# A change to a kernel

A Trainium2 kernel in raw Bass. Each change is traced through the code before it is run; then its result is given, and at the end why.

## The inputs

From the reference program:

~~~python
kernel_name = 'mk_xattn_ffn_d1_seqx_r4_f7578e'
_drawn_inputs = setup_inputs
def setup_inputs(seed: int=0):
    np.random.seed(seed)
    _w = jnp.asarray
    def _rec_inputs():
        import jax
        import jax.numpy as jnp
        _rk = jax.random.key(seed)
        x = 7.22e-05 + 1 * jax.random.normal(jax.random.fold_in(_rk, 1), (4, 512, 512), jnp.float32)
        _lenS = 512 - jax.random.randint(jax.random.fold_in(_rk, 7), (4,), 0, max(1, 512 // 4) + 1, jnp.int32)
        _lenS2 = 512 - jax.random.randint(jax.random.fold_in(_rk, 8), (4,), 0, max(1, 512 // 4) + 1, jnp.int32)
        _ctx_2048P = jax.random.normal(jax.random.fold_in(_rk, 11), (4, 16, 512), jnp.float32)
        _ctx_2048c = jax.random.dirichlet(jax.random.fold_in(_rk, 511), 0.3 * jnp.ones((16,), jnp.float32), (4, 512))
        _ctx_2048t = jnp.einsum('bsk,bkd->bsd', _ctx_2048c, _ctx_2048P)
        _ctx_2048t = _ctx_2048t * jax.lax.rsqrt(jnp.mean(jnp.square(_ctx_2048t)) + 1e-12) * 0.953939
        ctx_2048 = 4.13588e-05 + 0.999923 * (_ctx_2048t + 0.3 * jax.random.normal(jax.random.fold_in(_rk, 611), (4, 512, 512), jnp.float32))
        return (x, ctx_2048)
    x, ctx_2048 = _rec_inputs()
    def _L0_xattn_setup():
        import jax, jax.numpy as jnp
        import numpy as np
        N_HEAD = 8
        ALPHA = 5.0
        EPS = 1e-12
        def _l2norm(x, axis):
            n = jnp.sqrt(jnp.sum(x * x, axis=axis, keepdims=True))
            return x / jnp.maximum(n, EPS)
        key = jax.random.key(seed)
        kq, kk, kv = jax.random.split(key, 3)
        B, D, T = (4, 256, 512)
        q = jax.random.normal(kq, (B, D, T), dtype=jnp.float32)
        k = jax.random.normal(kk, (B, D, T), dtype=jnp.float32)
        v = jax.random.normal(kv, (B, D, T), dtype=jnp.float32)
        return {'q': q, 'k': k, 'v': v}
    _L0_xattn_all = _L0_xattn_setup()
    _L0_xattn_in = {k: v for k, v in _L0_xattn_all.items() if k in ()}
    del _L0_xattn_all
    def _L0_ffn_setup():
        import jax, jax.numpy as jnp
        import numpy as np
        B, T, D, E, H = (4, 512, 512, 4, 2048)
        TOPK = 2
        CAPACITY_FACTOR = 1
        key = jax.random.key(seed)
        k0, k1, k2, k3 = jax.random.split(key, 4)
        x = jax.random.normal(k0, (B, T, D), dtype=jnp.float32)
        Wg = jax.random.normal(k1, (D, E), dtype=jnp.float32) * 0.02
        bg = jnp.zeros((E,), dtype=jnp.float32)
        W1 = jax.random.normal(k2, (E, D, H), dtype=jnp.float32) * (1.0 / np.sqrt(D))
        W2 = jax.random.normal(k3, (E, H, D), dtype=jnp.float32) * (1.0 / np.sqrt(H))
        return {'x': x, 'Wg': Wg, 'bg': bg, 'W1': W1, 'W2': W2}
    _L0_ffn_all = _L0_ffn_setup()
    _L0_ffn_in = {k: v for k, v in _L0_ffn_all.items() if k in ('Wg', 'bg', 'W1', 'W2')}
    del _L0_ffn_all
    return {'x': x, 'ctx_2048': ctx_2048, 'L0_ffn_Wg': _L0_ffn_in['Wg'], 'L0_ffn_bg': _L0_ffn_in['bg'], 'L0_ffn_W1': _L0_ffn_in['W1'], 'L0_ffn_W2': _L0_ffn_in['W2']}
def setup_inputs(seed=0):
    import zlib
    import numpy as np
    out = dict(_drawn_inputs(seed))
    spreads = {'L0_ffn_bg': (0.0, 0.1)}
    factors = {}
    for name, (base, spread) in spreads.items():
        noise = np.random.default_rng([zlib.crc32(name.encode()), seed]).standard_normal(out[name].shape)
        drawn = base * np.exp(spread * noise) if base else spread * noise
        out[name] = jnp.asarray(drawn.astype(out[name].dtype))
    for name, factor in factors.items():
        out[name] = (out[name] * factor).astype(out[name].dtype)
    return out
~~~

## The kernel

This version passes the check below. Parts that the changes do not touch are left out, as marked.

~~~python
from contextlib import ExitStack
import concourse.bass as bass
from concourse import mybir
F32 = mybir.dt.float32
F32R = mybir.dt.float32r
BF16 = mybir.dt.bfloat16
I32 = mybir.dt.int32
U32 = mybir.dt.uint32
ALU = mybir.AluOpType
ACT = mybir.ActivationFunctionType
AX_X = mybir.AxisListType.X
P = 128
B, S, D = 4, 512, 512
HEADS = 8
DH = S // HEADS
ALPHA = 5.0
NORM_EPS2 = 1e-24
LN_EPS = 1e-5
N_TOK = B * S
UNITS = N_TOK // P
TT = D // P
E, H = 4, 2048
CAP = N_TOK // E
ST = CAP // P
KD = D // P
MT = H // P
CHUNK_M = 2
CHUNKS = MT // CHUNK_M
RAW_BUFS, SPLIT_BUFS = 2, 4
AHEAD = 2
XT_AT = 8
CW = CHUNK_M * P
HALF = KD * CW
KEY_LO, KEY_RANGE, WAYS, ROUNDS = -32.0, 64.0, 32, 6
KEY_CLAMP = 16.64
KEY_OUT = -128.0
# ... lines 37 to 43 stand in the diff
REP = NARROW // 2
C_IDENT, C_BEFORE, C_ONES, C_BLOCK, C_IOTA = (P * n for n in range(5))
# ... lines 46 to 52 stand in the diff
def constants():
    import numpy as np
    c = np.zeros((P, C_ALL), np.float32)
    p = np.arange(P)
    c[:, C_IDENT:C_IDENT + P] = np.eye(P)
    c[:, C_BEFORE:C_BEFORE + P] = (p[:, None] < p[None, :]) - 1.0
    c[:, C_ONES:C_ONES + P] = 1
    c[:, C_BLOCK:C_BLOCK + P] = p[:, None] // WAYS == p[None, :] // WAYS
# ... lines 61 to 67 stand in the diff
    c[:, C_RESET:C_ALL] = np.arange(E * 2 * UNITS) % (2 * UNITS) != 0
    return c
def xattn_moe_kernel(nc, x, ctx_in, Wg, bg, W1, W2, consts, out):
    x_rows = x.rearrange("b s d -> (b s) d")
    c_rows = ctx_in.rearrange("b s d -> (b s) d")
    out_rows = out.rearrange("b s d -> (b s) d")
    x2n_dram = nc.dram_tensor("x2n_dram", (N_TOK, D), F32, kind="Internal").ap()
    with ExitStack() as stack:
        def sem(name):
            return stack.enter_context(nc.semaphore(name))
        def keep(name, shape, dt=F32):
            return stack.enter_context(nc.sbuf_tensor(name, shape, dt))
        cst = keep("cst", [P, C_ALL])
        wg = keep("wg", [P, KD, NARROW])
        wg_e = keep("wg_e", [P, KD, E])
        bgb = keep("bgb", [P, E])
        raw = [keep(f"raw{n}", [P, 2 * HALF]) for n in range(RAW_BUFS)]
        w_hi = [keep(f"w_hi{n}", [P, 2 * HALF], F32R) for n in range(SPLIT_BUFS)]
        w_lo = [keep(f"w_lo{n}", [P, 2 * HALF], F32R) for n in range(SPLIT_BUFS)]
        logits = keep("logits", [P, UNITS, E])
        cmp_a = keep("cmp_a", [P, UNITS, E, E])
        cmp_b = keep("cmp_b", [P, UNITS, E, E])
# ... lines 90 to 93 left out
        p_sel = keep("p_sel", [P, UNITS, E])
        key = keep("key", [P, UNITS, E])
        key_b = keep("key_b", [P, UNITS, E])
        other = keep("other", [P, UNITS, E])
        clamped = keep("clamped", [P, UNITS, E])
        key_w = keep("key_w", [P, UNITS, E, WAYS])
        thr = keep("thr", [P, 1])
        low = keep("low", [P, 1])
        count = keep("count", [P, 1])
        enough = keep("enough", [P, 1], BF16)
        junk = keep("junk", [P, N_TOK - SIGNS], BF16)
        junk_a = keep("junk_a", [P, SIGNS], BF16)
        excess = keep("excess", [P, 1])
        rest0 = keep("rest0", [P, 1])
        n_next = keep("n_next", [P, 1])
        low_new = keep("low_new", [P, 1])
        high = keep("high", [P, 1])
        lowpick = keep("lowpick", [P, 2, E])
        t_low = keep("t_low", [P, E])
        t_high = keep("t_high", [P, E])
        mask = keep("mask", [P, E, 2, UNITS], BF16)
        before_b = keep("before_b", [P, P], BF16)
        ones_b = keep("ones_b", [P, P], BF16)
# ... lines 117 to 125 stand in the diff
        slot = keep("slot", [P, E, UNITS])
# ... lines 127 to 133 stand in the diff
        ident = cst[:, C_IDENT:C_IDENT + P]
        with ExitStack() as phase:
            def att(name, shape, dt=F32):
                return phase.enter_context(nc.sbuf_tensor(name, shape, dt))
            x_all = att("x_all", [P, UNITS, D])
            c_sb = [att(f"c_sb{n}", [P, D]) for n in range(2)]
            c_sq = att("c_sq", [P, D])
            x_norm = att("x_norm", [P, D])
            x_sq = att("x_sq", [P, D])
            k_hl = [[att(f"k_hl{h}{n}", [P, D], F32R) for n in range(2)] for h in range(2)]
            q_f = att("q_f", [P, D])
            q_hh = [[att(f"q_hh{h}{n}", [P, D], F32R) for n in range(2)] for h in range(2)]
            q_lo = [att(f"q_lo{n}", [P, D], F32R) for n in range(2)]
            v_t = [att(f"v_t{n}", [P, TT, 4, DH]) for n in range(2)]
            prob = [[att(f"prob{h}{n}", [P, D]) for n in range(2)] for h in range(2)]
            o_sb = att("o_sb", [P, D])
            p_sum = att("p_sum", [P, D])
            p_inv = att("p_inv", [P, D])
            o_norm = att("o_norm", [P, D])
            x2n = [att(f"x2n{n}", [P, D]) for n in range(2)]
            x2n_t = att("x2n_t", [P, KD, P])
            stats = att("stats", [P, 6])
            mv = att("mv", [P, 2])
            var_e = att("var_e", [P, 1])
            rstd = att("rstd", [P, 1])
            pad = att("pad", [P, 1])
            pad2 = att("pad2", [P, 1])
            stats2 = att("stats2", [P, 6])
            mv2 = att("mv2", [P, 2])
            var2_e = att("var2_e", [P, 1])
            rstd2 = att("rstd2", [P, 1])
            ss = att("ss", [P, 16])
            ss_max = att("ss_max", [P, 16])
            rnorm = [att(f"rnorm{n}", [P, 2, TT, 2]) for n in range(2)]
            wide_q = att("wide_q", [P, TT, 2, DH])
            power = att("power", [P, 16])
        with ExitStack() as phase:
            def ffn(name, shape, dt=F32):
                return phase.enter_context(nc.sbuf_tensor(name, shape, dt))
            xt_hi = ffn("xt_hi", [P, 2, KD, CAP], F32R)
            xt_lo = ffn("xt_lo", [P, 2, KD, CAP], F32R)
            x_got = ffn("x_got", [P, ST, D])
            o_got = ffn("o_got", [P, ST, D])
# ... lines 177 to 183 stand in the diff
        bank_m = stack.enter_context(nc.psum_tensor("bank_m", [P, 512], F32))
        s_ps, o_ps = four, two
        four_flat = four[:, :, :].rearrange("p a t -> p (a t)")
        acc_ps, z_ps = four, two
        ident_in = sem("ident_in")
        cst_in = sem("cst_in")
        wg_in = sem("wg_in")
        bg_in = sem("bg_in")
        wg_done = sem("wg_done")
        bf_done = sem("bf_done")
        x_in = [sem(f"x_in{n}") for n in range(2)]
        c_in = [sem(f"c_in{n}") for n in range(2)]
        v_ones = sem("v_ones")
        power_set = sem("power_set")
        bn_done = sem("bn_done")
        mv_done = sem("mv_done")
        var_done = sem("var_done")
        rstd_done = sem("rstd_done")
        khi_done = sem("khi_done")
        k_half = sem("k_half")
        k_split = sem("k_split")
        xn_done = sem("xn_done")
# ... lines 206 to 241 left out
        step = sem("step")
# ... lines 243 to 254 left out
        pay_done = sem("pay_done")
        oh_done = sem("oh_done")
        found_ready = sem("found_ready")
        idx_done = sem("idx_done")
        prob_done = sem("prob_done")
# ... lines 260 to 266 left out
        x_gathered = [sem(f"x_gathered{t}") for t in range(ST)]
# ... lines 268 to 300 left out
        def _(sp):
# ... lines 302 to 318 left out
            sp.dma_start(cst[:, C_BEFORE:], consts[:, C_BEFORE:]).then_inc(cst_in, 16)
# ... lines 320 to 322 left out
            sp.dma_start(bgb[:, :], bg.rearrange("(a e) -> a e", a=1).broadcast_to([P, E])).then_inc(bg_in, 16)
# ... lines 324 to 363 left out
            sp.wait_ge(scattered, 16 * ST * E)
        @block.gpsimd
        def _(pool):
# ... lines 367 to 383 left out
            def key_remainders(u, prepared):
# ... lines 385 to 390 left out
                for h in range(2):
# ... lines 392 to 394 left out
                    nc.gpsimd.tensor_tensor(k_hl[h][u[1]][DH * (1 - h):DH * (2 - h), :], c_sb[u[1]][ch, :],
                                                   k_hl[h][u[1]][ch, :].bitcast(F32), ALU.subtract
# ... lines 397 to 422 left out
            def first_low(c):
                pool.wait_ge(whi_done, c + 1)
                nc.gpsimd.tensor_tensor(w_lo[c][:, :], raw[c][:, :], w_hi[c][:, :].bitcast(F32), ALU.subtract
# ... lines 426 to 436 left out
            def gather_x(e):
                pool.wait_ge(idx_done, e + 1)
                for t in range(ST):
                    nc.gpsimd.indirect_dma_start(
                        x_got[:, t, :], None, x2n_dram,
                        bass.IndirectOffsetOnAxis(idx_all[:, e, t:t + 1], 0),
                        bounds_check=N_TOK - 1, oob_is_err=False).then_inc(x_gathered[t], 16)
            gather_x(0)
            for e in range(E):
                if e + 1 < E:
                    pool.wait_ge(xt_ready, ST * (e + 1))
                    gather_x(e + 1)
                if e > 0:
                    pool.wait_ge(scattered, 16 * ST * e)
                for t in range(ST):
                    nc.gpsimd.indirect_dma_start(
                        o_got[:, t, :], None, out_rows,
                        bass.IndirectOffsetOnAxis(idx_all[:, e, t:t + 1], 0),
                        bounds_check=N_TOK - 1, oob_is_err=False).then_inc(o_gathered, 16)
                for t in range(ST):
                    pool.wait_ge(y_done, ST * (e + 1) + t + 1)
                    nc.gpsimd.indirect_dma_start(
                        out_rows, bass.IndirectOffsetOnAxis(idx_all[:, e, t:t + 1], 0), o_got[:, t, :], None,
                        bounds_check=N_TOK - 1, oob_is_err=False).then_inc(scattered, 16)
        @block.scalar
        def _(act):
# ... lines 463 to 561 left out
            for t in range(ST):
# ... lines 563 to 566 left out
            def expert(e, last):
                for m in range(MT):
# ... lines 569 to 572 left out
                    if m % CHUNK_M == 0:
# ... lines 574 to 576 left out
                        elif not last:
# ... lines 578 to 580 left out
        def _(dve):
            def statistics(u):
# ... lines 583 to 590 left out
                nc.vector.tensor_scalar(var_e[:, :], mv[:, 1:2], LN_EPS, None, ALU.add).then_inc(var_done, 1)
            def normalize(u):
                n = number(u)
                dve.wait_ge(rstd_done, n + 1)
                nc.vector.tensor_scalar(x_norm[:, :], x_all[:, bass.ds(n, 1), :].rearrange("p a d -> p (a d)"),
                                        mv[:, 0:1], rstd[:, 0:1], ALU.subtract, ALU.mult).then_inc(xn_done, 1)
            def sum_query_squares(u):
                n = number(u)
                dve.wait_ge(xsq_done, n + 1)
                nc.vector.tensor_reduce(ss[:, 8:16], x_sq[:, :].rearrange("p (g d) -> p g d", d=DH), AX_X,
                                        ALU.add).then_inc(ssq_done, 1)
# ... lines 602 to 604 left out
            def sum_key_squares(u):
                n = number(u)
                dve.wait_ge(csq_done, n + 1)
                nc.vector.tensor_reduce(ss[:, 0:8], c_sq[:, :].rearrange("p (g d) -> p g d", d=DH), AX_X,
                                        ALU.add).then_inc(ssk_done, 1)
# ... lines 610 to 612 left out
            def take_logits(u):
                n = number(u)
                dve.wait_ge(logit_ready, n + 1)
                nc.vector.tensor_tensor(logits[:, bass.ds(n, 1), :].rearrange("p a e -> p (a e)"),
                                        bank_t[:, 0:E], bgb[:, :], ALU.add).then_inc(logit_done, 1)
            def queries(u, follow, reused):
# ... lines 619 to 622 left out
                nc.vector.scalar_tensor_tensor(q_f[:, :], x_norm[:, :], ALPHA, bank_m[:, :], ALU.mult, ALU.mult
# ... lines 624 to 632 left out
                for h in range(2):
                    ch = slice(DH * h, DH * (h + 1))
                    last = nc.vector.tensor_tensor(q_lo[u[1]][ch, :], q_f[ch, :],
                                                   q_hh[h][u[1]][ch, :].bitcast(F32), ALU.subtract)
                last.then_inc(q_split, 1)
            def widen_queries(u):
                dve.wait_ge(rq_done, number(u) + 1)
                nc.vector.tensor_copy(wide_q[:, :, :, :], rnorm[u[1]][:, 1, :, :].unsqueeze(3)
                                      .broadcast_to([P, TT, 2, DH])).then_inc(wq_done, 1)
# ... lines 642 to 645 left out
            def residual(u):
# ... lines 647 to 650 left out
                nc.vector.tensor_tensor(o_norm[:, :], o_sb[:, :], p_inv[:, :], ALU.mult).then_inc(on_done, 1)
                dve.wait_ge(on_done, n + 1)
                nc.vector.tensor_tensor(xu, xu, o_norm[:, :], ALU.add).then_inc(x2_done, 1)
# ... lines 654 to 660 left out
                nc.vector.tensor_scalar(var2_e[:, :], mv2[:, 1:2], LN_EPS, None, ALU.add).then_inc(var2_done, 1)
            def normalize_x2(u, reused):
                n = number(u)
                xu = x_all[:, bass.ds(n, 1), :].rearrange("p a d -> p (a d)")
                dve.wait_ge(rstd2_done, n + 1)
                if reused:
                    dve.wait_ge(x2n_stored[u[1]], 16 * u[0])
                nc.vector.tensor_scalar(x2n[u[1]][:, :], xu, mv2[:, 0:1], rstd2[:, 0:1], ALU.subtract, ALU.mult
                                        ).then_inc(x2n_done, 1)
            statistics((0, 0))
            normalize((0, 0))
            statistics((0, 1))
            sum_query_squares((0, 0))
            widen_queries((0, 0))
            sum_key_squares((0, 0))
            queries((0, 0), (0, 1), False)
            dve.wait_ge(cst_in, 16)
            dve.wait_ge(bg_in, 16)
            dve.wait_ge(wg_in, 16)
            nc.vector.tensor_copy(wg[:, :, :].rearrange("p k (r e) -> p k r e", e=E),
                                  wg_e[:, :, :].unsqueeze(2).broadcast_to([P, KD, NARROW // E, E])
                                  ).then_inc(wg_done, 1)
# ... lines 683 to 688 stand in the diff
            def unit(u, behind, ahead):
                if behind:
                    invert_sums(before(u))
                if ahead:
                    sum_key_squares(after(u))
                    queries(after(u), after(after(u)) if ahead > 1 else None, True)
                if behind:
                    residual(before(u))
                if ahead > 1:
                    sum_query_squares(after(after(u)))
                if behind:
                    normalize_x2(before(u), behind > 2)
                if behind > 1:
                    take_logits(before(before(u)))
                if ahead > 2:
                    statistics(after(after(after(u))))
                if ahead > 1:
                    widen_queries(after(after(u)))
            run_units(dve, unit)
            end = (UNITS // 2 - 1, 1)
            done = [0]
            def put(ins):
                done[0] += 1
                ins.then_inc(step, 1)
            def link(ins):
                put(ins)
                dve.wait_ge(step, done[0])
            def keys_of(a, b):
                four_d = [P, b - a, E, E]
                l_j = logits[:, a:b, :].unsqueeze(2).broadcast_to(four_d)
                l_i = logits[:, a:b, :].unsqueeze(3).broadcast_to(four_d)
                tie = cst[:, C_TIE:C_TIE + E * E].rearrange("p (i j) -> p i j", i=E).unsqueeze(1).broadcast_to(four_d)
                offd = cst[:, C_OFFD:C_OFFD + E * E].rearrange("p (i j) -> p i j", i=E).unsqueeze(1).broadcast_to(four_d)
                put(nc.vector.tensor_tensor(cmp_a[:, a:b, :, :], l_j, l_i, ALU.is_gt))
                link(nc.vector.tensor_tensor(cmp_b[:, a:b, :, :], l_j, l_i, ALU.is_equal))
                link(nc.vector.tensor_tensor(cmp_b[:, a:b, :, :], cmp_b[:, a:b, :, :], tie, ALU.mult))
                link(nc.vector.tensor_tensor(cmp_a[:, a:b, :, :], cmp_a[:, a:b, :, :], cmp_b[:, a:b, :, :], ALU.add))
                link(nc.vector.tensor_reduce(rank[:, a:b, :], cmp_a[:, a:b, :, :], AX_X, ALU.add))
                link(nc.vector.scalar_tensor_tensor(al[:, a:b, :], rank[:, a:b, :], 1.5, logits[:, a:b, :],
                                                    ALU.is_lt, ALU.mult))
                put(nc.vector.tensor_scalar(key_b[:, a:b, :], rank[:, a:b, :], 1.5, KEY_OUT, ALU.is_ge, ALU.mult))
                link(nc.vector.tensor_tensor(cmp_b[:, a:b, :, :], al[:, a:b, :].unsqueeze(2).broadcast_to(four_d),
                                             offd, ALU.mult))
                link(nc.vector.tensor_reduce(other[:, a:b, :], cmp_b[:, a:b, :, :], AX_X, ALU.add))
                nc.vector.tensor_tensor(margin[:, a:b, :], logits[:, a:b, :], other[:, a:b, :], ALU.subtract
                                        ).then_inc(margin_done, 1)
                dve.wait_ge(margin_done, 1 if a == 0 else 2)
                link(nc.vector.tensor_scalar(clamped[:, a:b, :], margin[:, a:b, :], KEY_CLAMP, -KEY_CLAMP,
                                             ALU.min, ALU.max))
                link(nc.vector.tensor_tensor(key[:, a:b, :], clamped[:, a:b, :], key_b[:, a:b, :], ALU.add))
                nc.vector.tensor_copy(key_w[:, a:b, :, :], key[:, a:b, :].unsqueeze(3).broadcast_to([P, b - a, E, WAYS])
                                      ).then_inc(key_done, 1)
            dve.wait_ge(logit_done, EARLY)
            keys_of(0, EARLY)
            width = KEY_RANGE / WAYS
            put(nc.vector.memset(low[:, :], KEY_LO))
            nc.vector.tensor_scalar(thr[:, :], cst[:, C_KVEC:C_KVEC + 1], width, KEY_LO, ALU.mult, ALU.add
                                    ).then_inc(thr_done, 1)
            invert_sums(end)
            take_logits(before(end))
            residual(end)
            normalize_x2(end, True)
            early = EARLY * P
            dve.wait_ge(key_t, 1)
            dve.wait_ge(thr_done, 1)
            link(nc.vector.tensor_scalar(junk[:, 0:early - SIGNS], four_flat[:, SIGNS:early], thr[:, 0:1], None,
                                         ALU.is_ge, ALU.add, accum_out=count0[:, :]))
            dve.wait_ge(signs_done, 1)
            put(nc.vector.scalar_tensor_tensor(rest0[:, :], count0[:, :], -2.0, excess[:, :], ALU.mult, ALU.add))
# ... lines 758 to 763 stand in the diff
                    dve.wait_ge(key_t, 2)
                    link(nc.vector.tensor_scalar(junk[:, early - SIGNS:], four_flat[:, early:], thr[:, 0:1], None,
                                                 ALU.is_ge, ALU.add, accum_out=count[:, :]))
                else:
                    dve.wait_ge(thr_done, r + 1)
                    link(nc.vector.tensor_scalar(junk[:, :], four_flat[:, SIGNS:], thr[:, 0:1], None,
                                                 ALU.is_ge, ALU.add, accum_out=count[:, :]))
                dve.wait_ge(signs_done, r + 1)
                nc.vector.scalar_tensor_tensor(enough[:, :], count[:, :], 2.0, (excess if r else rest0)[:, :],
                                               ALU.mult, ALU.is_ge).then_inc(enough_done, 1)
                if r < ROUNDS - 2:
                    put(nc.vector.tensor_scalar(thr_base[:, :], cst[:, C_KVEC:C_KVEC + 1], width / WAYS,
                                                low[:, 0:1], ALU.mult, ALU.add))
                if r == 0:
                    dve.wait_ge(e_neg, 1)
                    link(nc.vector.tensor_scalar(p_exp[:, :, :], p_exp[:, :, :], 1.0, None, ALU.add))
# ... lines 780 to 789 stand in the diff
                if final:
                    put(nc.vector.tensor_scalar(n_next[:, :], n_enough, 1.0, None, ALU.add))
                    link(nc.vector.scalar_tensor_tensor(low_new[:, :], n_enough, width, low[:, :],
                                                        ALU.mult, ALU.add))
                    link(nc.vector.scalar_tensor_tensor(high[:, :], n_next[:, :], width, low[:, :],
                                                        ALU.mult, ALU.add))
                elif r < ROUNDS - 2:
                    nc.vector.scalar_tensor_tensor(thr[:, :], n_enough, width, thr_base[:, :],
                                                   ALU.mult, ALU.add).then_inc(thr_done, 1)
                    link(nc.vector.scalar_tensor_tensor(low[:, :], n_enough, width, low[:, :],
                                                        ALU.mult, ALU.add))
                    width /= WAYS
                else:
                    link(nc.vector.scalar_tensor_tensor(low[:, :], n_enough, width, low[:, :],
                                                        ALU.mult, ALU.add))
                    width /= WAYS
                    nc.vector.tensor_scalar(thr[:, :], cst[:, C_KVEC:C_KVEC + 1], width, low[:, 0:1],
                                            ALU.mult, ALU.add).then_inc(thr_done, 1)
            for n, end_of in enumerate((low_new, high)):
                nc.vector.tensor_scalar(lowpick[:, n, :], cst[:, C_PICK:C_PICK + E], end_of[:, 0:1], None, ALU.mult
                                        ).then_inc(pick_done, 1)
            dve.wait_ge(t_ready, 1)
            put(nc.vector.tensor_copy(t_low[:, :], bank_t[:, 0:E]))
            link(nc.vector.tensor_copy(t_high[:, :], bank_t[:, E:2 * E]))
            three_d = [P, E, UNITS]
            key_e = key[:, :, :].rearrange("p t e -> p e t")
            put(nc.vector.tensor_tensor(ge[:, :, :], key_e, t_low[:, :].unsqueeze(2).broadcast_to(three_d),
                                        ALU.is_ge))
            link(nc.vector.tensor_tensor(mask[:, :, 0, :], key_e, t_high[:, :].unsqueeze(2).broadcast_to(three_d),
                                         ALU.is_gt))
            nc.vector.tensor_tensor(mask[:, :, 1, :], ge[:, :, :], mask[:, :, 0, :], ALU.subtract
                                    ).then_inc(mask_done, 1)
            put(nc.vector.tensor_scalar(s_c[:, :, :], ge[:, :, :], -NO_SLOT, NO_SLOT, ALU.mult, ALU.add))
            dve.wait_ge(pre_ready, 1)
            flat = E * 2 * UNITS
            link(nc.vector.tensor_tensor_scan(scan[:, :], cst[:, C_RESET:C_RESET + flat], two[0][:, flat:2 * flat],
                                              0.0, ALU.mult, ALU.add))
            link(nc.vector.tensor_tensor(pre[:, :, :, :].rearrange("p e g t -> p (e g t)"), two[0][:, 0:flat],
                                         scan[:, :], ALU.add))
            link(nc.vector.tensor_tensor(pre[:, :, :, :], pre[:, :, :, :], mask[:, :, :, :], ALU.mult))
            link(nc.vector.tensor_tensor(slot[:, :, :], pre[:, :, 0, :], s_c[:, :, :], ALU.add))
            link(nc.vector.tensor_tensor(slot[:, :, :], slot[:, :, :], pre[:, :, 1, :], ALU.add))
            link(nc.vector.tensor_scalar(s_hi[:, :, :], slot[:, :, :], float(P), None, ALU.is_ge))
            for s in range(2, ST):
                link(nc.vector.scalar_tensor_tensor(s_hi[:, :, :], slot[:, :, :], float(s * P), s_hi[:, :, :],
                                                    ALU.is_ge, ALU.add))
            link(nc.vector.scalar_tensor_tensor(s_lo[:, :, :], s_hi[:, :, :], -float(P), slot[:, :, :],
                                                ALU.mult, ALU.add))
            dve.wait_ge(x2_stored, 16 * UNITS)
            for n in range(2):
                dve.wait_ge(x2n_stored[n], 16 * UNITS // 2)
            def one_hot(e, a, b):
                shape = [P, b - a, P]
                nc.vector.tensor_tensor(onehot[e % 2][:, a:b, :],
# ... lines 844 to 873 stand in the diff
                dve.wait_ge(whi_done, n + 1)
                nc.vector.tensor_tensor(w_lo[c % SPLIT_BUFS][:, :], raw[c % RAW_BUFS][:, :],
                                        w_hi[c % SPLIT_BUFS][:, :].bitcast(F32), ALU.subtract
                                        ).then_inc(wlo_done, 1)
            def split_tokens(e, t, parity):
                g = ST * e + t
                bank = (bank_t, bank_m)[t % 2][:, :].rearrange("p (a k t) -> p a k t", a=1, k=KD)
                hi = xt_hi[:, bass.ds(parity, 1), :, t * P:(t + 1) * P]
                lo = xt_lo[:, bass.ds(parity, 1), :, t * P:(t + 1) * P]
                dve.wait_ge(xt_ready, g + 1)
                nc.vector.tensor_copy(hi, bank).then_inc(xthi_done, 1)
                dve.wait_ge(xthi_done, g + 1)
                nc.vector.tensor_tensor(lo, bank, hi.bitcast(F32), ALU.subtract).then_inc(xt_split, 1)
            for t in range(ST):
                dve.wait_ge(xthi_done, t + 1)
                nc.vector.tensor_tensor(xt_lo[:, 0, :, t * P:(t + 1) * P],
                                        (bank_t, bank_m)[t % 2][:, :].rearrange("p (k t) -> p k t", k=KD),
                                        xt_hi[:, 0, :, t * P:(t + 1) * P].bitcast(F32), ALU.subtract
                                        ).then_inc(xt_split, 1)
            dve.wait_ge(found_ready, 2)
            one_hot(3, 0, UNITS)
            slots_of(2)
            slots_of(3)
            nc.vector.memset(credit[:, :], 0.0).then_inc(y_done, ST)
            def expert(e, last):
                for m in range(MT):
                    dve.wait_ge(gelu_done, MT * e + m + 1)
                    nc.vector.tensor_tensor(h_lo[m % 2][:, :], h_f[m % 2][:, :], h_hi[m % 2][:, :].bitcast(F32),
                                            ALU.subtract).then_inc(h_split, 1)
                    if m % CHUNK_M == 0:
# ... lines 904 to 906 left out
                        elif not last:
                            split_lo(e + 1, c - CHUNKS)
                    if not last and XT_AT <= m < XT_AT + ST:
                        split_tokens(e + 1, m - XT_AT, (e + 1) % 2)
                dve.wait_ge(o_gathered, 16 * ST * (e + 1))
                for t in range(ST):
                    dve.wait_ge(acc_ready, ST * e + t + 1)
                    nc.vector.scalar_tensor_tensor(o_got[:, t, :], acc_ps[:, t, :], prob_all[:, bass.ds(e, 1), t],
                                                   o_got[:, t, :], ALU.mult, ALU.add).then_inc(y_done, 1)
            run_experts(dve, expert)
        @block.tensor
        def _(pe):
# ... lines 919 to 955 left out
                pe.wait_ge(x2n_done, number(u) + 1)
                for k in range(KD):
                    last = nc.tensor.transpose(bank_t[:, k * P:(k + 1) * P], x2n[u[1]][:, k * P:(k + 1) * P],
                                               ident)
                last.then_inc(x2t_ready, 1)
            def router_logits(u):
                pe.wait_ge(x2t_taken, number(u) + 1)
                for k in range(KD):
                    last = nc.tensor.matmul(bank_t[:, 0:NARROW], x2n_t[:, k, :], wg[:, k, :],
                                            start=(k == 0), stop=(k == KD - 1))
                last.then_inc(logit_ready, 1)
            pe.wait_ge(ident_in, 16)
            transpose_queries((0, 0))
            values((0, 0))
            spread_queries((0, 0))
            pe.wait_ge(q_done, 1)
            transpose_queries((0, 1))
            pe.wait_ge(q_split, 1)
            pe.wait_ge(q_twice, 1)
            pe.wait_ge(k_split, 1)
            scores((0, 0), 0, False)
            def unit(u, behind, ahead):
# ... lines 978 to 984 stand in the diff
                        pe.wait_ge(logit_done, n - 2)
                    else:
                        pe.wait_ge(csq_done, n + 1)
                    values(after(u))
                    spread_queries(after(u))
                pe.wait_ge(v_taken, n + 1)
                weighted_values(u, 0, behind > 0)
                scores(u, 2, True)
                if behind > 1:
                    if ahead:
                        pe.wait_ge(csq_done, n + 2)
                    else:
                        pe.wait_ge(logit_done, n - 2)
                    transpose_x2(before(before(u)))
                weighted_values(u, 1)
                scores(u, 3, True)
                if behind > 1:
                    router_logits(before(before(u)))
                weighted_values(u, 2)
                if ahead > 1:
                    pe.wait_ge(q_done, n + 2)
                    transpose_queries(after(after(u)))
# ... lines 1007 to 1014 left out
            def transpose_keys(a, b, part):
                pe.wait_ge(key_done, part)
                for t in range(a, b):
                    last = nc.tensor.transpose(four[:, t // 4, (t % 4) * P:(t % 4 + 1) * P],
                                               key_w[:, t, :, :].rearrange("p e w -> p (e w)"), ident)
                last.then_inc(key_t, 1)
            pe.wait_ge(logit_done, UNITS - 2)
            transpose_x2(before(end))
            router_logits(before(end))
            pe.wait_ge(exp_done, TT * UNITS)
            transpose_keys(0, EARLY, 1)
            pe.wait_ge(logit_done, UNITS - 1)
            transpose_x2(end)
            router_logits(end)
            transpose_keys(EARLY, UNITS, 2)
            for r in range(ROUNDS):
                pe.wait_ge(enough_done, r + 1)
                nc.tensor.matmul(bank_m[:, 0:1], block_b[:, :], enough[:, :], start=True, stop=True
                                 ).then_inc(n_ready, 1)
            pe.wait_ge(pick_done, 2)
            nc.tensor.matmul(bank_t[:, 0:2 * E], cst[:, C_ONES:C_ONES + P],
                             lowpick[:, :, :].rearrange("p n e -> p (n e)"), start=True, stop=True
                             ).then_inc(t_ready, 1)
            pe.wait_ge(mask_done, 1)
            flat = E * 2 * UNITS
            mask_flat = mask[:, :, :, :].rearrange("p e g t -> p (e g t)")
# ... lines 1041 to 1057 stand in the diff
                    last = nc.tensor.transpose(bank[:, k * P:(k + 1) * P], x_got[:, t, k * P:(k + 1) * P], ident)
                last.then_inc(xt_ready, 1)
            def up(e, m, parity):
                pe.wait_ge(wlo_done, CHUNKS * e + m // CHUNK_M + 1)
                c, z = (m // CHUNK_M) % SPLIT_BUFS, z_ps[m % 2]
                for k in range(KD):
                    w = slice(k * CW + (m % CHUNK_M) * P, k * CW + (m % CHUNK_M + 1) * P)
                    x_h = xt_hi[:, bass.ds(parity, 1), k, :].rearrange("p a t -> p (a t)")
                    x_l = xt_lo[:, bass.ds(parity, 1), k, :].rearrange("p a t -> p (a t)")
                    nc.tensor.matmul(z[:, :], w_hi[c][:, w], x_h, start=(k == 0), stop=False)
                    nc.tensor.matmul(z[:, :], w_hi[c][:, w], x_l, start=False, stop=False)
                    last = nc.tensor.matmul(z[:, :], w_lo[c][:, w], x_h, start=False, stop=(k == KD - 1))
                last.then_inc(z_ready, 1)
            def down(e, m):
                c = (m // CHUNK_M) % SPLIT_BUFS
                w = slice(HALF + (m % CHUNK_M) * D, HALF + (m % CHUNK_M + 1) * D)
                pe.wait_ge(h_split, MT * e + m + 1)
                for t in range(ST):
                    if m == 0:
                        pe.wait_ge(y_done, ST * e + t + 1)
                    h = slice(t * P, (t + 1) * P)
                    nc.tensor.matmul(acc_ps[:, t, :], h_hi[m % 2][:, h], w_hi[c][:, w],
                                     start=(m == 0), stop=False)
                    nc.tensor.matmul(acc_ps[:, t, :], h_hi[m % 2][:, h], w_lo[c][:, w], start=False, stop=False)
                    last = nc.tensor.matmul(acc_ps[:, t, :], h_lo[m % 2][:, h], w_hi[c][:, w], start=False,
                                            stop=(m == MT - 1))
                    if m == MT - 1:
                        last.then_inc(acc_ready, 1)
            find(0)
            find(1)
            for t in range(ST):
                pe.wait_ge(x_gathered[t], 16)
# ... lines 1090 to 1099 stand in the diff
                    if m < MT - 1:
                        up(e, m + 1, e % 2)
                    elif not last:
                        pe.wait_ge(xt_split, ST * (e + 2))
                        up(e + 1, 0, (e + 1) % 2)
                    down(e, m)
                    if not last and XT_AT <= m < XT_AT + ST:
                        pe.wait_ge(x_gathered[m - XT_AT], 16 * (e + 2))
                        pe.wait_ge(xt_split, ST * (e + 1) + m - XT_AT - 1)
                        transpose_tokens(m - XT_AT)
            run_experts(pe, expert)
_INS = ["x", "ctx_2048", "L0_ffn_Wg", "L0_ffn_bg", "L0_ffn_W1", "L0_ffn_W2"]
def kernel(**inputs):
    import concourse.bacc as bacc
    import numpy as np
    from concourse.bass_utils import run_bass_kernel_spmd
    nc = bacc.Bacc("TRN2", target_bir_lowering=False, num_devices=1)
    arrays, args = {}, []
    for name, a in [(n, np.ascontiguousarray(inputs[n])) for n in _INS] + [("consts", constants())]:
        arrays[f"in_{name}"] = a
        args.append(nc.dram_tensor(f"in_{name}", a.shape, F32, kind="ExternalInput").ap())
    out = nc.dram_tensor("out_0", (B, S, D), F32, kind="ExternalOutput").ap()
# ... lines 1122 to 1124 left out
~~~

## The check

Each version is built for the chip and then run in the instruction-level simulator with its race detector on. The run must end, and the outputs must be finite and agree with the reference within bounds. A version can fail by a data race, a semaphore race, a deadlock, NaN or inf, wrong values, a read of memory that it has not written, or a refusal by the build. The simulator fills memory that was never written with NaN and refuses most reads of bytes that still belong to an earlier tile.

## Change 1, to the kernel above

~~~diff
--- before.py
+++ after.py
@@ -37,7 +37,7 @@
 NO_SLOT = 4096.0
 SIGNS = 2 * CAP
 QUARTERS = 4
-PAY = 3
+PAY = 5
 NO_TOKEN = 2.0 * N_TOK
 EARLY = UNITS - 2
 NARROW = 64
@@ -46,7 +46,7 @@
 C_KVEC = 5 * P
 C_PICK = C_KVEC + 1
 C_TOK = C_PICK + E
-C_TIE = C_TOK + UNITS
+C_TIE = C_TOK + 2 * UNITS
 C_OFFD = C_TIE + E * E
 C_RESET = C_OFFD + E * E
 C_ALL = C_RESET + E * 2 * UNITS
@@ -61,7 +61,8 @@
     c[:, C_IOTA:C_IOTA + P] = p[None, :]
     c[:, C_KVEC] = p % WAYS + 1
     c[:, C_PICK:C_PICK + E] = p[:, None] == WAYS * np.arange(E)[None, :]
-    c[:, C_TOK:C_TOK + UNITS] = p[:, None] + P * np.arange(UNITS)[None, :] - NO_TOKEN
+    c[:, C_TOK:C_TOK + UNITS] = P * np.arange(UNITS)[None, :] - NO_TOKEN
+    c[:, C_TOK + UNITS:C_TIE] = p[:, None]
     i, j = np.divmod(np.arange(E * E), E)
     c[:, C_TIE:C_TIE + E * E] = j < i
     c[:, C_OFFD:C_OFFD + E * E] = j != i
@@ -117,9 +118,9 @@
         block_b = keep("block_b", [P, P], BF16)
         thr_base = keep("thr_base", [P, 1])
         count0 = keep("count0", [P, 1])
-        p_hi = keep("p_hi", [P, UNITS, E], F32R)
-        p_lo = keep("p_lo", [P, UNITS, E], F32R)
-        sel = keep("sel", [P, E, UNITS, ST])
+        p_rest = keep("p_rest", [P, UNITS, E])
+        parts = keep("parts", [P, E, UNITS, PAY], BF16)
+        sel = keep("sel", [P, E, UNITS, ST], BF16)
         ge = keep("ge", [P, E, UNITS])
         scan = keep("scan", [P, E * 2 * UNITS])
         pre = keep("pre", [P, E, 2, UNITS])
@@ -127,7 +128,8 @@
         s_hi = keep("s_hi", [P, E, UNITS])
         s_c = keep("s_c", [P, E, UNITS])
         s_lo = keep("s_lo", [P, E, UNITS])
-        pay = keep("pay", [P, E, UNITS, ST, PAY], F32R)
+        pay = keep("pay", [P, E, UNITS, ST, PAY], BF16)
+        row = keep("row", [P, E, ST])
         idx_all = keep("idx_all", [P, E, ST], U32)
         prob_all = keep("prob_all", [P, E, ST])
         credit = keep("credit", [P, 1])
@@ -177,7 +179,7 @@
             h_f = [ffn(f"h_f{n}", [P, CAP]) for n in range(2)]
             h_hi = [ffn(f"h_hi{n}", [P, CAP], F32R) for n in range(2)]
             h_lo = [ffn(f"h_lo{n}", [P, CAP], F32R) for n in range(2)]
-            onehot = [ffn(f"onehot{n}", [P, UNITS, P], F32R) for n in range(2)]
+            onehot = [ffn(f"onehot{n}", [P, UNITS, P], BF16) for n in range(2)]
         four = stack.enter_context(nc.psum_tensor("four", [P, 4, 512], F32))
         two = [stack.enter_context(nc.psum_tensor(f"two{n}", [P, 512], F32)) for n in range(2)]
         bank_t = stack.enter_context(nc.psum_tensor("bank_t", [P, 512], F32))
@@ -683,6 +685,9 @@
             nc.vector.tensor_copy(before_b[:, :], cst[:, C_BEFORE:C_BEFORE + P]).then_inc(bf_done, 1)
             nc.vector.tensor_copy(ones_b[:, :], cst[:, C_ONES:C_ONES + P]).then_inc(bf_done, 1)
             nc.vector.tensor_copy(block_b[:, :], cst[:, C_BLOCK:C_BLOCK + P]).then_inc(bf_done, 1)
+            for n in range(2):
+                nc.vector.tensor_copy(parts[:, :, :, n], cst[:, C_TOK + n * UNITS:C_TOK + (n + 1) * UNITS]
+                                      .unsqueeze(1).broadcast_to([P, E, UNITS])).then_inc(bf_done, 1)
             sum_query_squares((0, 1))
             statistics((1, 0))
             widen_queries((0, 1))
@@ -758,6 +763,8 @@
             take_logits(end)
             dve.wait_ge(logit_done, UNITS)
             keys_of(EARLY, UNITS)
+            def part(n):
+                return parts[:, :, :, n].rearrange("p e t -> p t e")
             for r in range(ROUNDS):
                 final = r == ROUNDS - 1
                 if r == 0:
@@ -780,10 +787,12 @@
                 elif r == 1:
                     link(nc.vector.reciprocal(p_sel[:, :, :], p_exp[:, :, :]))
                 elif r == 2:
-                    link(nc.vector.tensor_copy(p_hi[:, :, :], p_sel[:, :, :]))
+                    link(nc.vector.tensor_copy(part(2), p_sel[:, :, :]))
                 elif r == 3:
-                    put(nc.vector.tensor_tensor(p_lo[:, :, :], p_sel[:, :, :], p_hi[:, :, :].bitcast(F32),
-                                                ALU.subtract))
+                    link(nc.vector.tensor_tensor(p_rest[:, :, :], p_sel[:, :, :], part(2), ALU.subtract))
+                    link(nc.vector.tensor_copy(part(3), p_rest[:, :, :]))
+                elif r == 4:
+                    put(nc.vector.tensor_tensor(part(4), p_rest[:, :, :], part(3), ALU.subtract))
                 dve.wait_ge(step, done[0])
                 dve.wait_ge(n_ready, r + 1)
                 n_enough = bank_m[:, 0:1]
@@ -844,30 +853,29 @@
                                         cst[:, C_IOTA:C_IOTA + P].unsqueeze(1).broadcast_to(shape),
                                         s_lo[:, e, a:b].unsqueeze(2).broadcast_to(shape), ALU.is_equal
                                         ).then_inc(oh_done, 1)
-            def payload(a, b):
-                shape = [P, b - a, UNITS, ST]
-                link(nc.vector.tensor_tensor(sel[:, a:b, :, :], s_hi[:, a:b, :].unsqueeze(3).broadcast_to(shape),
-                                             cst[:, C_IOTA:C_IOTA + ST].unsqueeze(1).unsqueeze(1).broadcast_to(shape),
+            def payload(e):
+                shape = [P, UNITS, ST]
+                link(nc.vector.tensor_tensor(sel[:, e, :, :], s_hi[:, e, :].unsqueeze(2).broadcast_to(shape),
+                                             cst[:, C_IOTA:C_IOTA + ST].unsqueeze(1).broadcast_to(shape),
                                              ALU.is_equal))
-                tok = cst[:, C_TOK:C_TOK + UNITS].unsqueeze(1).unsqueeze(3).broadcast_to(shape)
-                hi, lo = (part[:, :, a:b].bitcast(F32).rearrange("p t e -> p e t").unsqueeze(3).broadcast_to(shape)
-                          for part in (p_hi, p_lo))
-                for n, what in enumerate((tok, hi, lo)):
-                    nc.vector.tensor_tensor(pay[:, a:b, :, :, n], sel[:, a:b, :, :], what, ALU.mult
-                                            ).then_inc(pay_done, 1)
+                nc.vector.tensor_tensor(pay[:, e, :, :, :], sel[:, e, :, :].unsqueeze(3).broadcast_to(shape + [PAY]),
+                                        parts[:, e, :, :].unsqueeze(2).broadcast_to(shape + [PAY]), ALU.mult
+                                        ).then_inc(pay_done, 1)
             def slots_of(e):
                 got = four[:, e, 0:ST * PAY].rearrange("p (s c) -> p s c", c=PAY)
                 dve.wait_ge(found_ready, e + 1)
-                nc.vector.tensor_scalar(idx_all[:, e, :], got[:, :, 0], NO_TOKEN, None, ALU.add).then_inc(idx_done, 1)
-                nc.vector.tensor_reduce(prob_all[:, e, :], got[:, :, 1:PAY], AX_X, ALU.add).then_inc(prob_done, 1)
-            payload(0, 1)
+                link(nc.vector.tensor_reduce(row[:, e, :], got[:, :, 0:2], AX_X, ALU.add))
+                nc.vector.tensor_scalar(idx_all[:, e, :], row[:, e, :], NO_TOKEN, None, ALU.add).then_inc(idx_done, 1)
+                nc.vector.tensor_reduce(prob_all[:, e, :], got[:, :, 2:PAY], AX_X, ALU.add).then_inc(prob_done, 1)
+            payload(0)
             for a in range(0, UNITS, UNITS // QUARTERS):
                 one_hot(0, a, a + UNITS // QUARTERS)
-            payload(1, E)
-            one_hot(1, 0, UNITS // 2)
+            payload(1)
             slots_of(0)
-            one_hot(1, UNITS // 2, UNITS)
+            one_hot(1, 0, UNITS)
+            payload(2)
             one_hot(2, 0, UNITS)
+            payload(3)
             slots_of(1)
             def split_lo(e, c):
                 n = CHUNKS * e + c
@@ -978,7 +986,7 @@
                 n = number(u)
                 if behind == 2:
                     pe.wait_ge(wg_done, 1)
-                    pe.wait_ge(bf_done, 3)
+                    pe.wait_ge(bf_done, 5)
                 scores(u, 1, behind > 0)
                 if ahead:
                     if behind > 2:
@@ -1041,17 +1049,17 @@
             nc.tensor.matmul(two[0][:, flat:2 * flat], ones_b[:, :], mask_flat, start=True, stop=True)
             nc.tensor.matmul(two[0][:, 0:flat], before_b[:, :], mask_flat, start=True, stop=True
                              ).then_inc(pre_ready, 1)
-            def find(e, a=0, b=UNITS):
-                pe.wait_ge(pay_done, PAY if e == 0 else 2 * PAY)
-                parts = (QUARTERS, 2, 1, 1)
-                for t in range(a, b):
-                    if t % (UNITS // parts[e]) == 0:
-                        pe.wait_ge(oh_done, sum(parts[:e]) + t // (UNITS // parts[e]) + 1)
+            def find(e):
+                pe.wait_ge(pay_done, e + 1)
+                for t in range(UNITS):
+                    if e == 0 and t % (UNITS // QUARTERS) == 0:
+                        pe.wait_ge(oh_done, t // (UNITS // QUARTERS) + 1)
+                    elif t == 0:
+                        pe.wait_ge(oh_done, QUARTERS + e)
                     last = nc.tensor.matmul(four[:, e, 0:ST * PAY], onehot[e % 2][:, t, :],
                                             pay[:, e, t, :, :].rearrange("p s c -> p (s c)"),
                                             start=(t == 0), stop=(t == UNITS - 1))
-                if b == UNITS:
-                    last.then_inc(found_ready, 1)
+                last.then_inc(found_ready, 1)
             def transpose_tokens(t):
                 bank = (bank_t, bank_m)[t % 2]
                 for k in range(KD):
@@ -1090,10 +1098,9 @@
                 if t >= 2:
                     pe.wait_ge(xt_split, t - 1)
                 transpose_tokens(t)
-            find(2, 0, UNITS // 2)
+            find(2)
             pe.wait_ge(xt_split, ST)
             up(0, 0, 0)
-            find(2, UNITS // 2, UNITS)
             find(3)
             def expert(e, last):
                 for m in range(MT):
~~~

### Trace

1. The hunks in order:
   - `PAY` goes from 3 to 5.
   - `C_TIE` moves up by `UNITS`.
   - `constants()` splits the token number into two column groups.
   - `p_hi`, `p_lo` go; `p_rest` (F32) and `parts` (BF16) come; `sel` becomes BF16.
   - `pay` becomes BF16; `row` is new.
   - `onehot` becomes BF16.
   - Two copies into `parts` are added on the vector queue, each incrementing `bf_done`.
   - `part(n)` is defined; rounds 2, 3 and 4 fill `parts` columns 2, 3 and 4.
   - `payload` works per expert, with one `pay_done` each; `slots_of` gains a reduce into `row`; the calls are reordered.
   - The tensor queue's `bf_done` wait goes from 3 to 5.
   - `find` loses its halves, with new counts on `pay_done` and `oh_done`; `find(2)` is issued whole before `up(0, 0, 0)`.

2. Constants. `UNITS` = 16, `N_TOK` = 2048, `NO_TOKEN` = 4096. `c[:, C_TOK:C_TOK + UNITS]` holds 128·t − 4096, from −4096 to −2176. `c[:, C_TOK + UNITS:C_TIE]` is 16 columns wide and holds p. Is either rounded in BF16? The first values are 128·k with |k| ≤ 32 and the second are at most 127; both fit eight significant bits. All later offsets derive from `C_TIE`, and the host array is sized by `C_ALL`. The values are exact.

3. Space. Per partition the kept tiles change as follows: `p_hi` and `p_lo` −512, `p_rest` +256, `parts` +640 (4·16·5·2), `sel` −512, `pay` 3072 to 2560, `row` +64, `cst` +64. That is −512 in all. Each `onehot` falls from 8192 to 4096. The requirement shrinks. `onehot` is last in the printed FFN list, so its new range lies inside its old one relative to the phase base. Vector writes to it still follow `dve.wait_ge(x2_stored, 16 * UNITS)` and the `x2n_stored` waits.

4. The two early copies. Their source is `cst`; who filled it? `sp.dma_start(cst[:, C_BEFORE:], ...)` covers `C_TOK`, and `dve.wait_ge(cst_in, 16)` stands above the copies. The input [P,16] is broadcast to [P,4,16], and the output `parts[:, :, :, n]` has the same shape with a step of 5 elements. Both lie in SBUF with even byte addresses. `bf_done` gets 3 + 2 = 5, so `pe.wait_ge(bf_done, 5)` is met exactly. Could that wait hang? The copies are issued before `run_units(dve, unit)`, and the wait comes in the tensor unit with `behind == 2`. It is reachable.

5. Is the later vector read of `parts` columns 0 and 1 ordered after these copies? No vector instruction waits on `bf_done`. The Trainium skill's VectorE page warns that issue order on that engine does not make a read-after-write safe without a semaphore. The path is indirect: tensor waits `bf_done` ≥ 5, which needs all five increments, and afterwards runs `last.then_inc(key_t, 1)`; vector waits `dve.wait_ge(key_t, 1)` before round 0. `payload` comes later still. That chain closes it.

6. Probability parts. Round 1 links `reciprocal` into `p_sel`, so it is complete. Round 2: `link(tensor_copy(part(2), p_sel))`; the output is [P,16,4] viewed from [P,4,16], matching `p_sel`. Round 3 links `p_rest` = `p_sel` − `part(2)`, then links `part(3)`. Round 4 puts `p_rest` − `part(3)` into `part(4)`, followed by `dve.wait_ge(step, done[0])`. `ROUNDS` = 6, so round 4 exists. Mixed F32 and BF16 inputs are already used by `pre` times `mask`. Three BF16 parts carry about 24 bits, so precision stays near F32. All five columns are filled before any payload.

7. `payload(e)`. `shape` is [P,16,4]. `s_hi[:, e, :].unsqueeze(2)` and iota [P,1,4] both broadcast to it, and `sel[:, e, :, :]` matches. The product shape is [P,16,4,5]: `sel` steps (4,1,0), `parts` steps (5,0,1), output contiguous. That is three free dimensions, the same rank as `keys_of`, whose `l_j` has steps (E,0,1) over [P,b−a,4,4]. `s_hi` was linked, `sel` is linked before the product, and 0 or 1 times a BF16 value is exact. Each `pay` slice is written once, so there is no overwrite hazard.

8. `find` operands: `onehot` [128,128] BF16 and `pay[:, e, t, :, :]` flattened to 20 contiguous BF16 columns, into `four[:, e, 0:20]`, F32. Both operands are BF16, one bank per expert, `start` at t = 0 and `stop` at t = 15. Does F32 accumulation spoil the token? A filled slot has one nonzero term per column: `row` = 128·t − 4096 + p, and adding 4096 gives 128·t + p. Unselected tokens have slot 4096: `s_hi` = 3, `s_lo` = 3712, outside iota's 0..127, so `onehot` is zero there.

9. Counts. `payload(0)` gives `pay_done` 1; `one_hot(0, ...)` gives `oh_done` 1..4; `payload(1)` 2; `one_hot(1)` 5; `payload(2)` 3; `one_hot(2)` 6; `payload(3)` 4; `one_hot(3)` 7. `find(0)` waits 1 and 1..4, at t = 0, 4, 8, 12. `find(1)` waits 2 and 4+1 = 5, `find(2)` 3 and 6, `find(3)` 4 and 7. One engine raises each semaphore, so a count names one producer.

10. Buffer reuse. `one_hot(2)` overwrites `onehot[0]`, read by `find(0)`; `slots_of(0)` waits `found_ready` ≥ 1 earlier. `one_hot(3)` overwrites `onehot[1]`, read by `find(1)`; `dve.wait_ge(found_ready, 2)` precedes it. Does the last find matmul's increment cover the others? The skill's TensorE page says matmuls start and end in program order, so yes.

11. Cycles. Vector reaches `slots_of(0)` needing `find(0)`, whose inputs precede it. Tensor's `find(1)` needs `one_hot(1)`, which follows `slots_of(0)`, and `found_ready` 1 is already raised. Gather needs `idx_done` 1, from `slots_of(0)`. `find(2)` needs only `payload(2)` and `one_hot(2)`, both before the vector token splits. Those splits need `transpose_tokens`, issued before `find(2)`. `find(3)` needs `one_hot(3)`, after the splits, whose tensor work precedes it. `slots_of(3)` then frees `credit`. `up(0, 0, 0)` waits `wlo_done`; some split producers are left out, but nothing new stands between them and tensor. No cycle appears.

12. PSUM. `find(e)` overwrites key data in `four`. Vector count reads are linked, and `signs_done` is awaited before `payload`. `slots_of(e)` reads bank e after its find completed, while tensor may write bank e+1: different banks. `row` is linked before `idx_all` reads it, and `prob_all` reduces columns 2..4. `down` waits on `y_done`, released by the `credit` memset issued after `slots_of(3)`. The last PSUM read before it is the `prob_all` reduce. The skill says VectorE is strict FIFO and the next op does not start until the pipe empties unless not held; both outputs start at quadrant 0 of SBUF, so the memset may start early. `slots_of(3)` still has a linked reduce before that. `down(0, 0)` on bank 3 follows `h_split` for expert 0, which vector raises after the memset on the same queue, behind another cross-engine wait. No new exposure is found.

13. No fault is found. The riskiest new access is the vector read of `parts` columns 0 and 1, closed by `pe.wait_ge(bf_done, 5)` with `dve.wait_ge(key_t, 1)`. The forecast is a pass; the remaining doubt lies in the left-out lines.

Verdict before the run: it passes the check (chance of passing: 88 in 100).

### Result

The version passed the check.

## Why change 1 passed

A near version failed with a data race:

~~~text
RaceCondition: Single-core race (core 0)
WRITE(row) without proper synchronization with prior op READ(row) which is DVE instruction #515, but this WRITE is only synchronized with DVE instructions through #514.
Prior Instruction I-1964 : DVE TensorScalarPtr wait:S[step]>=70 out=[dt.uint32@idx_all_set+8:[[16, 128], [1, 4]]] in=[dt.float32@row_set:[[4, 128], [1, 4]], 4096] op0=AluOpType.add reverse0=False op1=AluOpType.bypass reverse1=False apply_transpose=False is_tensor_scalar_addr=False is_scalar_tensor_tensor=False is_tensor_tensor_scan=False negate_second_output=False  update:S[idx_done]++1
[cut]
~~~

From that version to this one:

~~~diff
--- before.py
+++ after.py
@@ -130,5 +130,5 @@
         s_lo = keep("s_lo", [P, E, UNITS])
         pay = keep("pay", [P, E, UNITS, ST, PAY], BF16)
-        row = keep("row", [P, ST])
+        row = keep("row", [P, E, ST])
         idx_all = keep("idx_all", [P, E, ST], U32)
         prob_all = keep("prob_all", [P, E, ST])
@@ -865,6 +865,6 @@
                 got = four[:, e, 0:ST * PAY].rearrange("p (s c) -> p s c", c=PAY)
                 dve.wait_ge(found_ready, e + 1)
-                link(nc.vector.tensor_reduce(row[:, :], got[:, :, 0:2], AX_X, ALU.add))
-                nc.vector.tensor_scalar(idx_all[:, e, :], row[:, :], NO_TOKEN, None, ALU.add).then_inc(idx_done, 1)
+                link(nc.vector.tensor_reduce(row[:, e, :], got[:, :, 0:2], AX_X, ALU.add))
+                nc.vector.tensor_scalar(idx_all[:, e, :], row[:, e, :], NO_TOKEN, None, ALU.add).then_inc(idx_done, 1)
                 nc.vector.tensor_reduce(prob_all[:, e, :], got[:, :, 2:PAY], AX_X, ALU.add).then_inc(prob_done, 1)
             payload(0)
~~~

The place that could most easily have broken is `row`, written once per expert in `slots_of`. `row = keep("row", [P, E, ST])` gives each expert its own four values, so `row[:, e, :]` is written once and no later reduce overwrites an earlier read.

The near version used one `[P, ST]` tile. Its message names the read: `TensorScalarPtr` (DVE #515), input `row_set`, output `idx_all_set+8`. With `ST` = 4 and the offset counted in elements, that is e = 2. The writer is cut off; likely it is the reduce of `slots_of(3)`, issued straight after `slots_of(2)`.

The `link` covers only the reduce before #515, which agrees with "through #514". #515 raises `idx_done`, which no printed vector line waits on. `dve.wait_ge(found_ready, 4)` reaches back only to `one_hot(3)`, through `oh_done`, and that precedes `slots_of(2)`.

Earlier pairs were ordered. Between experts 0 and 1 stands the `link` in `payload(2)`. Between 1 and 2, `find(2)` follows tensor's wait for `xt_split` 2, raised after `slots_of(1)`.

The deciding rule comes from the message: queue order alone does not order a vector write after an earlier vector read. The skill's VectorE page measures only read-after-write, so harm on a chip from the shared tile is not run.

The trace in hindsight. The pass rests on steps 2 to 11: bytes, part values, counts and buffer reuse all recount. The gap is in step 12, whose "`row` is linked before `idx_all` reads it" is true but tests only the read after the write. It never asks whether the next expert's reduce overwrites a `row` still being read, and step 13 ranks `parts` as riskiest. Step 11 rests partly on left-out `wlo_done` producers, and step 5 speaks for vector lines partly left out. The run settles the step 11 doubt about a cycle for the simulator.

To carry over. When a change adds a scratch tile to a helper called once per expert, check the next call's write against the previous call's last read, and find the wait or the separate slice that orders them on the same engine.
